# A change to a kernel

A Trainium2 kernel in raw Bass. Each change is traced through the code before it is run; then its result is given, and at the end why.

## The inputs

From the reference program:

~~~python
kernel_name = 'mk_xattn_ffn_d4_seqx_r4_a3c9ac'
~~~

The reference program's inputs, by name, type and shape:

~~~text
x: float32 [1, 2048, 256]
ctx_768: float32 [1, 1601, 192]
mask_BxS2_bf1: bool [1, 1601]
L0_xattn_Wq: float32 [256, 256]
L0_xattn_bq: float32 [256]
L0_xattn_Wkv: float32 [512, 192]
L0_xattn_bkv: float32 [512]
L0_xattn_Wo: float32 [256, 256]
L0_xattn_bo: float32 [256]
L0_ffn_gate_weight: float32 [16, 256]
L0_ffn_expert_up: float32 [16, 256, 128]
L0_ffn_expert_down: float32 [16, 128, 256]
L0_ffn_shared_up: float32 [256, 512]
L0_ffn_shared_down: float32 [512, 256]
L1_xattn_wq: float32 [256, 256]
L1_xattn_bq: float32 [256]
L1_xattn_wk: float32 [192, 256]
L1_xattn_bk: float32 [256]
L1_xattn_wv: float32 [192, 256]
L1_xattn_bv: float32 [256]
L1_xattn_wo: float32 [256, 256]
L1_xattn_bo: float32 [256]
L1_ffn_router_w: float32 [8, 256]
L1_ffn_w1: float32 [8, 1024, 256]
L1_ffn_b1: float32 [8, 1024]
L1_ffn_w2: float32 [8, 256, 1024]
L1_ffn_b2: float32 [8, 256]
L2_xattn_Wq: float32 [256, 256]
L2_xattn_bq: float32 [256]
L2_xattn_Wk: float32 [256, 192]
L2_xattn_bk: float32 [256]
L2_xattn_Wv: float32 [256, 192]
L2_xattn_bv: float32 [256]
L2_xattn_Wo: float32 [256, 256]
L2_xattn_bo: float32 [256]
L2_ffn_Wg: float32 [256, 8]
L2_ffn_bg: float32 [8]
L2_ffn_We: float32 [8, 256, 256]
L2_ffn_be: float32 [8, 256]
L3_xattn_Wq: float32 [256, 256]
L3_xattn_Wk: float32 [192, 256]
L3_xattn_Wv: float32 [192, 256]
L3_xattn_Wo: float32 [256, 256]
L3_ffn_router_w: float32 [256, 16]
L3_ffn_router_b: float32 [16]
L3_ffn_w_gate: float32 [16, 256, 352]
L3_ffn_w_up: float32 [16, 256, 352]
L3_ffn_w_down: float32 [16, 352, 256]
L3_ffn_sw_gate: float32 [256, 352]
L3_ffn_sw_up: float32 [256, 352]
L3_ffn_sw_down: float32 [352, 256]
~~~

## The kernel

This version passes the check below. Parts that the changes do not touch are left out, as marked.

~~~python
import concourse.bass as bass
from concourse import mybir
from contextlib import ExitStack
T, D, S, DC = 2048, 256, 1601, 192
P = 128
NT = T // P
Q = 512
NQ = T // Q
TPQ = Q // P
NK = (S + P - 1) // P
KREM = S - (NK - 1) * P
NG = 4
# ... lines 13 to 31 left out
class Count:
    def __init__(self, sem, n=0):
        self.sem, self.n, self.it, self.per, self.first = sem, n, None, 0, 0
    def loop(self, it, first, per):
        self.it, self.first, self.per, self.start = it, first, per, self.n
# ... lines 37 to 39 left out
    def step(self, more=1):
        self.n += more
    def at(self, back=0):
        v = self.n - back
        assert v > 0, self.sem
        return v if self.it is None or self.per == 0 else (self.it - self.first) * self.per + v
# ... lines 46 to 48 left out
def side_schedule(g, hpg, first, last, queries=False):
# ... lines 50 to 54 left out
    early = [("max", (g + 2) % NG, u, c) for u in range(half) for c in range(4)] if nxt2 else []
    jobs = late + early[:6] + ([("turn", (g + 1) % NG)] if nxt1 else []) + early[6:]
    spread = NK if nxt2 else NK - 3
    cut = chunk_of(len(jobs), spread) + [len(jobs)] * (NK - spread)
    slots = [jobs[cut[k]:cut[k + 1]] for k in range(NK)]
    if g == 0 and not first:
        for i in range(TPQ // 2):
            slots[8 + 2 * i].append(("out", i))
    if g == 0 and first and queries:
# ... lines 64 to 72 left out
def early_jobs(L, hpg):
    at = {0: dict(aggr=20, root=21, norm=22, turn=24, query=26, split=28, first=33, per=2),
          2: dict(aggr=16, root=17, norm=18, turn=20, query=22, split=25, first=30, per=3)}[L]
    jobs, slots = side_prologue(hpg), {}
    for n, job in enumerate(jobs):
        slots.setdefault(at["first"] + n // at["per"], []).append(job)
# ... lines 79 to 85 left out
def projection_order(L, part):
    keys, values = [("key", u) for u in range(8)], [("value", v) for v in range(NK)]
# ... lines 88 to 93 left out
LATE_VALUES = {1: range(4, 7), 2: range(7, 10), 3: range(10, NK)}
# ... lines 95 to 99 left out
        self.last, self.n = [None, None], 0
    def take(self, kind):
        buf, before = self.n % 2, self.last[self.n % 2]
# ... lines 103 to 105 left out
        self.last[buf] = (self.counts[kind].sem, self.counts[kind].n,
                          self.landed[kind][buf].sem, self.landed[kind][buf].n)
        return buf, before
def build(nc, A, out):
# ... lines 110 to 120 left out
    with ctx:
        def sb(name, shape, dt=f32, stack=ctx):
            return stack.enter_context(nc.sbuf_tensor(name, shape, dt))
        def sem(name):
            return ctx.enter_context(nc.semaphore(name))
        X = sb("x_res", [P, NT, D])
# ... lines 127 to 130 left out
        mask_u8 = sb("mask_u8", [P, NK], u8)
        mask_col = sb("mask_col", [P, NK])
# ... lines 133 to 144 left out
        stat = sb("stat", [P, NT, 6])
        mv = sb("mv", [P, NT, 2])
        rstd = sb("rstd", [P, NT])
        shift = sb("shift", [P, NT])
        WQ = sb("wq", [P, 2, D])
        BQ = sb("bq", [P, 2])
        BQS = sb("bq_scaled", [P, 2])
        WK0 = sb("wk0", [P, D])
        WK1 = sb("wk1", [DC - P + 1, D])
        WV0 = sb("wv0", [P, D])
        WV1 = sb("wv1", [DC - P + 1, D])
        WO = sb("wo", [P, NG // 2, D])
        BO = sb("bo", [P, D])
        first = ExitStack()
        with first:
            mask_row_u8 = sb("mask_row_u8", [1, S], u8, first)
        att = ExitStack()
        with att:
            PR = [sb(f"probs{i}", [P, 2, Q], f32, att) for i in range(4)]
            OS = [sb(f"o_sum{i}", [P, Q], f32, att) for i in range(2)]
            RD = sb("recip", [P, 16], f32, att)
            DEN = [sb(f"row_sum{i}", [32, 64], f32, att) for i in range(2)]
            RDX = [sb(f"recip_wide{i}", [P, Q], f32, att) for i in range(2)]
            OT = sb("o_t", [P, NG // 2, Q], f32, att)
            KS = sb("k_stack", [100, 16, S], bf16, att)
            V = sb("v", [P, NK, 512], f32, att)
            QS = [sb(f"q_stack{i}", [100, 4, Q], bf16, att) for i in range(4)]
            MX4 = [sb(f"mx4_{i}", [P, 16, 4], f32, att) for i in range(2)]
            MX = [sb(f"mx{i}", [P, 16], f32, att) for i in range(2)]
            MN = sb("m_neg", [16, P], f32, att)
            MR = sb("m_rest", [16, P], f32, att)
            MP = sb("m_part", [16, 4, P], bf16, att)
            QK = [sb(f"qk{i}", [P, Q], f32, att) for i in range(2)]
            QP = [sb(f"qk_part{i}", [P, 3, Q], bf16, att) for i in range(2)]
            XNC = sb("xn_chunk", [P, TPQ, D], f32, att)
            XNQ = [XNC[:]] + [PR[d][:].rearrange("p a (b n) -> p (a b) n", n=D) for d in range(1, NQ)]
        ln2 = ExitStack()
        with ln2:
            sb("skip_sums", [P, 4 * 2 * Q + 2 * Q + 2 * 64 + 16 + 2 * Q + NG // 2 * Q + Q], f32, ln2)
            sb("skip_keys", [100, 16, S], bf16, ln2)
            sb("skip_values", [P, NK, 512], f32, ln2)
            XN = sb("xn", [P, NT, D], f32, ln2)
        tab, rows_tab = ExitStack(), ExitStack()
        small, dense, routing, all_l1 = ExitStack(), ExitStack(), ExitStack(), ExitStack()
        def routing_buffers(tag, stack):
            b = dict(zip("prob sel masked".split(),
                         [sb(f"{n}_{tag}", [P, NT, 16], f32, stack) for n in "prob sel masked".split()]))
            b["turned"] = sb(f"turned_{tag}", [P, 2 * NT * 16], f32, stack)
            b["rank"], b["within"] = (b["turned"][:, i * NT * 16:(i + 1) * NT * 16].rearrange("p (t e) -> p t e", e=16)
                                      for i in range(2))
            if tag == "s":
                b["t4"] = [sb(f"t4_{tag}_{i}", [P, NT, 4], f32, stack) for i in range(6)]
            b["r1"] = sb(f"r1_{tag}", [P, NT], f32, stack)
            b["big"] = [sb(f"big_{tag}_{i}", [P, 16, 16], f32, stack) for i in range(2)]
            return b
        with tab:
            comb = sb("comb", [P, NT, 20], f32, tab)
            first_place = sb("first_place", [P, 16], f32, tab)
            B2 = sb("b2", [8, D], f32, tab)
            count_up = sb("count_up", [P, P], f32, tab)
            with small:
                WUS = [sb(f"w_up_s{i}", [P, 1024], f32, small) for i in range(2)]
                silu_ffn = ExitStack()
                with silu_ffn:
                    HTS = [sb(f"h_t_s{i}", [P, 1, Q], f32, silu_ffn) for i in range(2)]
                combT_small = sb("comb_t_s", [8, T], f32, small)
                routing_small = routing_buffers("s", small)
            rows_tab.__enter__()
            B2B = sb("b2_all", [P, 8 * D], f32, rows_tab)
            NE = sb("expert_tiles", [P, 8], f32, rows_tab)
            EB = sb("expert_begin", [P, 8], f32, rows_tab)
            EE = sb("expert_end", [P, 8], f32, rows_tab)
            TF = sb("tile_expert", [P, TILES], f32, rows_tab)
            TE = sb("tile_expert_i", [P, TILES], i32, rows_tab)
            TM = sb("tile_match", [P, TILES], f32, rows_tab)
# ... lines 220 to 273 left out
        s_xn = sem("s_xn")
# ... lines 275 to 300 left out
        s_pr = sem("s_pr")
# ... lines 302 to 311 left out
        s_sf = sem("s_sf")
# ... lines 313 to 369 left out
        def key_rows(k):
            return P if k < NK - 1 else KREM
# ... lines 372 to 380 left out
        def _(sp):
# ... lines 382 to 500 left out
            sp.dma_start(X[:, 0:TPQ, :], x_chunks[0]).then_inc(s_x0, 16)
# ... lines 502 to 504 left out
            for c in range(1, NQ):
                sp.dma_start(X[:, c * TPQ:(c + 1) * TPQ, :], x_chunks[c]).then_inc(s_in, 16)
# ... lines 507 to 524 left out
            sp.dma_start(mask_u8[:, 0:NK - 1], A["mask"][:, 0:P * (NK - 1)].rearrange("a (k p) -> p (a k)", p=P),
                         allow_slow_non_contiguous=True).then_inc(s_mask, 16)
            sp.dma_start(mask_u8[0:KREM, NK - 1:NK], A["mask"][:, P * (NK - 1):S].rearrange("a p -> p a"),
# ... lines 528 to 545 left out
            for L in range(4):
# ... lines 547 to 562 left out
                pairs = NK * a["hpg"] // 2
                def iteration(it, first, last):
                    for g in range(NG):
                        if not (first and g == 0):
                            pv.step(pairs)
                        if not (last and g > 0):
                            if not (first and g == 0):
                                sp.wait_ge(s_pv, pv.at())
                            if first:
                                wait_landed(qd)
                            load_queries(L, (it, 3) if g == 0 else (it + 1, g - 1), (g + 3) % 4)
                        if not (first and g == 0):
                            os_.step()
                            move_row_sums()
                            spread_reciprocals()
                        if L in AHEAD and first and g == 0:
                            for d in range(1, 3):
                                for m in range(2):
                                    store_query_parts(d, m)
                        if not (last and g == NG - 1):
                            store_max_rows(L, (g + 1) % NG)
                        if L in AHEAD and first and g == 0:
                            for m in range(2):
                                store_query_parts(3, m)
                iteration(0, True, False)
                for it in range(1, NQ - 1):
                    iteration(it, False, False)
                iteration(NQ - 1, False, True)
# ... lines 591 to 602 left out
                def store_normalized():
                    for c in range(NQ):
                        sp.wait_ge(s_xn, (NQ + 1) * L + c + 2)
                        sp.dma_start(x_rows.rearrange("(c t p) d -> c p t d", t=TPQ, p=P)[c],
                                     XN[:, c * TPQ:(c + 1) * TPQ, :]).then_inc(s_px, 16)
# ... lines 608 to 620 left out
                    def at(name):
                        return A[name][bass.ds(e, 1)].rearrange("a p x -> (a p) x")
# ... lines 623 to 659 left out
                elif L == 1:
# ... lines 661 to 685 left out
                else:
# ... lines 687 to 701 left out
                    def store_result(c):
                        sp.wait_ge(s_ix, ix0[L] + 2 * TPQ * (c + 1))
                        sp.dma_start(out.rearrange("(c t p) d -> c p t d", t=TPQ, p=P)[c],
                                     X[:, c * TPQ:(c + 1) * TPQ, :]).then_inc(s_out, 16)
# ... lines 706 to 717 left out
        def _(pool):
# ... lines 719 to 727 left out
            def normalize_chunk(d, into):
                for i in range(TPQ):
                    t = d * TPQ + i
                    last = pool.tensor_scalar(into[:, i, :], X[:, t, :], mv[:, t, 0:1], rstd[:, t:t + 1],
                                              ALU.subtract, ALU.mult)
                last.then_inc(s_xp, 1)
            def link(ins):
                n[0] += 1
                ins.then_inc(s_const, 1)
                pool.wait_ge(s_const, n[0])
            def masks():
                pool.wait_ge(s_mask, 3 * 16)
                link(pool.memset(mask_col[:], 0.0))
                for r, lo, hi in ((P, 0, NK - 1), (KREM, NK - 1, NK)):
                    link(pool.tensor_copy(mask_col[0:r, lo:hi], mask_u8[0:r, lo:hi]))
                    link(pool.tensor_scalar(mask_col[0:r, lo:hi], mask_col[0:r, lo:hi], 1.0, -MASKED,
                                            ALU.subtract, ALU.mult))
                link(pool.tensor_scalar(mask_row, mask_row_u8[:], 1.0, -MASKED, ALU.subtract, ALU.mult))
# ... lines 746 to 749 left out
            def split(qk, qp_, n, done):
                link(pool.tensor_tensor(qk[:, 0:n], qk[:, 0:n], qp_[:, 0, 0:n], ALU.subtract))
                link(pool.tensor_copy(qp_[:, 1, 0:n], qk[:, 0:n]))
                pool.tensor_tensor(qp_[:, 2, 0:n], qk[:, 0:n], qp_[:, 1, 0:n], ALU.subtract).then_inc(done, 1)
# ... lines 754 to 785 left out
            for L in range(4):
# ... lines 787 to 803 left out
                def divide_sums(g):
# ... lines 805 to 807 left out
                    if g % 2 == 0:
                        pool.tensor_tensor(pair, OS[0][:], RDX[0][:], ALU.mult).then_inc(s_ot, 1)
                    else:
                        link(pool.tensor_tensor(OS[1][:], OS[1][:], RDX[1][:], ALU.mult))
                        pool.tensor_tensor(pair, pair, OS[1][:], ALU.add).then_inc(s_ot, 1)
                def split_max_rows():
# ... lines 814 to 819 left out
                    link(pool.tensor_tensor(rest, neg, MP[0:4 * hpg, 1, :], ALU.subtract))
                    link(pool.tensor_copy(MP[0:4 * hpg, 2, :], rest))
                    pool.tensor_tensor(MP[0:4 * hpg, 3, :], rest, MP[0:4 * hpg, 2, :], ALU.subtract).then_inc(s_mp, 1)
# ... lines 823 to 846 left out
                if L < 3:
                    wa.step(16 * 5)
                    pool.wait_ge(s_wa, wa.at())
                    pool.wait_ge(s_xn, NQ * L + L + 1)
                    pool.wait_ge(s_xp, (NQ - 1) * (L + 1))
                    pool.wait_ge(s_const, n[0])
                    for t in range(NT):
                        last = pool.tensor_tensor(X[:, t, :], X[:, t, :], BO[:], ALU.add)
# ... lines 855 to 926 left out
                elif L == 3:
# ... lines 928 to 949 left out
        def _(act):
# ... lines 951 to 966 left out
            def root(lo=0, hi=NT):
                stat_c.step()
                act.wait_ge(s_stat, stat_c.at())
                act.activation(rstd[:, lo:hi], mv[:, lo:hi, 1], ACT.Sqrt).then_inc(s_std, 1)
# ... lines 971 to 1028 left out
            def normalize_ahead():
                act.wait_ge(s_rs, rs.at())
                for d in range(1, NQ):
                    for i in range(TPQ):
                        t = d * TPQ + i
                        last = act.activation(XNQ[d][:, i, :], X[:, t, :], ACT.Identity,
                                              bias=shift[:, t:t + 1], scale=rstd[:, t:t + 1])
                    last.then_inc(s_xp, 1)
            def early_part(at, n):
                if n == at["root"]:
                    root(0, TPQ)
# ... lines 1040 to 1044 left out
            for L in range(4):
# ... lines 1046 to 1050 left out
                if L == 0:
                    root(0, TPQ)
# ... lines 1053 to 1060 left out
                    root(TPQ, NT)
# ... lines 1062 to 1071 left out
                    xt.step()
                    act.wait_ge(s_xt, xt.at())
                    for half in range(2):
                        act.activation(xnT[:, half, d * Q:(d + 1) * Q], PS[:, half, :], ACT.Copy).then_inc(s_xtc, 1)
                    for m in range(2):
                        qj.step()
                        act.wait_ge(s_qj, qj.at())
                        buf = take("query")
                        for dst in (QK[buf][:], QP[buf][:, 0, :]):
                            last = act.activation(dst, PS[:, 2 + m, :], ACT.Identity, bias=BQS[:, m:m + 1], scale=scale)
                        last.then_inc(s_qe, 1)
                    if L == 0:
                        for n in LATE_VALUES[d]:
                            copy_values(0, n)
                pair = [0]
                def exps(k):
                    r = key_rows(k)
                    bias = mask_col if L == 3 else None
                    for j in range(npair):
                        b = pair[0] % 2
                        sc.step()
                        act.wait_ge(s_sc, sc.at())
                        if pv.n > 3:
                            act.wait_ge(s_pv, pv.at(3))
                        pv.step()
                        act.activation(PR[pair[0] % 4][0:r, :, :], PS[0:r, 2 * b:2 * b + 2, :], ACT.Exp,
                                       bias=mask_col[0:r, k:k + 1] if L == 3 else zero_col[0:r, :],
                                       scale=1.0).then_inc(s_pr, 1)
                        pair[0] += 1
                def copy_sums(g):
                    o.step(NK * npair)
                    act.wait_ge(s_pv, o.at())
                    if ot.n > 1:
# ... lines 1105 to 1112 stand in the diff
                                copy_sums((g - 1) % NG)
# ... lines 1114 to 1120 stand in the diff
                rl.step()
                act.wait_ge(s_rl, rl.at())
                act.activation(wide[:, :, dh:pw], RD[:, 0:TPQ * hpg].unsqueeze(2).to_broadcast([P, TPQ * hpg, dh]),
                               ACT.Copy).then_inc(s_rw, 1)
                act.activation(warm[:], zero_col[:], ACT.Sqrt)
                fence(act, fences)
# ... lines 1127 to 1133 stand in the diff
                LT = (routing_small if L in (0, 2) else routing_large)["turned"]
                act.activation(LT[:, 0:Q], PS[:, 5, :], ACT.Copy).then_inc(s_lt, 1)
                lc.step()
                act.wait_ge(s_lc, lc.at())
                act.activation(PB[:, :, 0:E], LG[:, :, 0:E], ACT.Sigmoid if L == 0 else ACT.Exp).then_inc(s_ex, 1)
                if L < 3:
                    copy_projections(L + 1, 0)
                if L == 2:
                    for c in range(NQ):
                        ctc.step()
                        act.wait_ge(s_ct, ctc.at())
                        act.activation(combT_small[:, c * Q:(c + 1) * Q], PS[0:8, c % 2, :], ACT.Copy).then_inc(s_ctc, 1)
                if L == 2:
                    dn.step(4 * NT)
                    at, _ = early_jobs(L, ATT[L + 1]["hpg"])
                    for n in range(4 * NT):
                        early_part(at, n)
                    root(TPQ, NT)
                elif L == 0:
                    at, _ = early_jobs(L, ATT[L + 1]["hpg"])
                    for n in range(len(dense_units(0))):
                        h.step()
                        act.wait_ge(s_h, h.at())
                        if dn.n > TPQ:
                            act.wait_ge(s_y, dn.at(TPQ))
                        dn.step(TPQ)
                        act.activation(HTS[n % 2][:, 0, :], PS[:, n % 2, :], ACT.Silu).then_inc(s_hr, 1)
                        early_part(at, n)
                    hr.step(len(dense_units(0)))
                    root(TPQ, NT)
                elif L == 1:
                    act.wait_ge(s_bt, 1)
                    act.activation(BT[:].rearrange("p i q -> p q i"),
# ... lines 1167 to 1184 left out
                    root(0, TPQ)
# ... lines 1186 to 1189 left out
                    root(TPQ, NT)
                    for n in range(7, NK):
# ... lines 1192 to 1220 left out
                            c.end(8)
                if L == 3:
                    fence(act, fences)
        @block.vector
        def _(dve):
            fences = [0]
            v = Count(s_v)
            std, xn = Count(s_std), Count(s_xn)
            kc, qc, kp, qp = Count(s_kc), Count(s_qc), Count(s_kp), Count(s_qp)
            tab_ready, bq = Count(s_tab), Count(s_bq)
            staged = Staging({"key": Count(s_kp), "query": Count(s_qp)},
                             {"key": [Count(s) for s in s_kd], "query": [Count(s) for s in s_qd]})
            sj, md = Count(s_sj), Count(s_md)
            os_ = Count(s_os)
            lg, ex = Count(s_lg), Count(s_ex)
            gl = Count(s_gl)
            by = Count(s_by)
            h, sg, dn, y, yf = Count(s_h), Count(s_sg), Count(s_y, Y_FREE), Count(s_y, Y_FREE), Count(s_yf, YF_FREE)
            sf, rs_in = Count(s_sf), Count(s_dn)
            yd = [Count(q) for q in s_yd]
            ix, yg = Count(s_ix), [Count(q) for q in s_yg]
            up, tr = Count(s_up), Count(s_tr)
            def link(ins):
                ins.then_inc(s_v, 1)
                v.step()
                dve.wait_ge(s_v, v.at())
            def variances(lo, hi):
                dve.wait_ge(s_v, v.at())
                for t in range(lo, hi):
                    last = dve.bn_aggr(mv[:, t, :], stat[:, t, :])
                link(last)
                dve.tensor_scalar(mv[:, lo:hi, 1], mv[:, lo:hi, 1], EPS, None, ALU.add).then_inc(s_stat, 1)
            def deviations(lo, hi):
# ... lines 1254 to 1262 stand in the diff
                dve.sem_inc(s_rs, 1)
            def normalized(c, into):
                for i in range(TPQ):
                    t = c * TPQ + i
                    last = dve.tensor_scalar(into[i], X[:, t, :], mv[:, t, 0:1], rstd[:, t:t + 1],
                                             ALU.subtract, ALU.mult)
# ... lines 1269 to 1277 stand in the diff
                    last = dve.tensor_tensor(tiles, tiles, XN[:, c * TPQ:(c + 1) * TPQ, :], ALU.add)
                if keep:
                    link(last)
            def normalize_chunk(c):
                normalized(c, [XNC[:, i, :] for i in range(TPQ)])
            def split(qk, parts, n, done):
                link(dve.tensor_tensor(qk[:, 0:n], qk[:, 0:n], parts[:, 0, 0:n], ALU.subtract))
                link(dve.tensor_copy(parts[:, 1, 0:n], qk[:, 0:n]))
                dve.tensor_tensor(parts[:, 2, 0:n], qk[:, 0:n], parts[:, 1, 0:n], ALU.subtract).then_inc(done, 1)
            fence(dve, fences)
            dve.wait_ge(s_x0, 16)
            for t in range(TPQ):
                last = dve.bn_stats(stat[:, t, :], X[:, t, :])
            link(last)
            variances(0, TPQ)
            deviations(0, TPQ)
            normalize_chunk(0)
            for n, kind in enumerate(FIRST_UNITS):
                buf, _ = staged.take(kind)
                if kind == "key":
                    kc.step()
                    dve.wait_ge(s_kc, kc.at())
                    u = FIRST_UNITS[:n].count("key")
                    split(QK[buf], QP[buf], min(Q, S - u * Q), s_kp)
                else:
                    qc.step()
                    dve.wait_ge(s_qc, qc.at())
                    split(QK[buf], QP[buf], Q, s_qp)
            dve.wait_ge(s_in, 3 * 16)
            for t in range(TPQ, NT):
                last = dve.bn_stats(stat[:, t, :], X[:, t, :])
            link(last)
            variances(TPQ, NT)
            deviations(TPQ, NT)
            shifts()
            def attention_jobs(L):
# ... lines 1314 to 1317 left out
                def side(job, it):
# ... lines 1319 to 1322 left out
                    if job[0] == "max":
                        _, g, u, c = job
                        ins = dve.reduce_max(MX4[g % 2][:, u, c:c + 1], PS[:, bank, 0:CK[c]], AX.X)
                        ins.then_inc(s_sf, 1)
                        if u == units - 1 and c == 3:
                            dve.wait_ge(s_sf, sf.at())
                            dve.reduce_max(MX[g % 2][:, 0:units], MX4[g % 2][:, 0:units, :], AX.X).then_inc(s_mx, 1)
                    elif job[0] == "turn":
                        neg, rest = MN[0:units, :], MR[0:units, :]
                        dve.tensor_scalar(neg, PS[0:units, bank, 0:P], -1.0, None, ALU.mult).then_inc(s_sf, 1)
                        dve.wait_ge(s_sf, sf.at())
                        dve.sem_inc(s_mn, 1)
                        if ahead[0]:
# ... lines 1336 to 1338 left out
                            link(dve.tensor_tensor(rest, neg, MP[0:units, 1, :], ALU.subtract))
                            link(dve.tensor_copy(MP[0:units, 2, :], rest))
                            dve.tensor_tensor(MP[0:units, 3, :], rest, MP[0:units, 2, :], ALU.subtract).then_inc(s_mp, 1)
                            md.step(16 * NG * NQ)
                    elif job[0] == "den":
                        odd = job[1] % 2
                        sums = PS[:, bank, :].rearrange("p (a w) -> p a w", w=pw)[:, :, dh - odd]
                        dve.reciprocal(RD[:, 0:nd], sums).then_inc(s_sf, 1)
                        dve.wait_ge(s_sf, sf.at())
                        dve.sem_inc(s_rl, 1)
                    elif job[0] == "spread":
                        pair = OT[:, job[1] // 2, :]
                        dve.wait_ge(s_ot, NG * NQ * (L + 1) - 1)
                        dve.tensor_tensor(OS[1][:], OS[1][:], PS[:, bank, :], ALU.mult).then_inc(s_sf, 1)
                        dve.wait_ge(s_sf, sf.at())
                        dve.tensor_tensor(pair, pair, OS[1][:], ALU.add).then_inc(s_ot, 1)
                    elif job[0] == "xturn":
                        _, d, half = job
                        dve.tensor_copy(xnT[:, half, d * Q:(d + 1) * Q], PS[:, bank, :]).then_inc(s_sf, 1)
                        if half == 1:
                            dve.wait_ge(s_sf, sf.at())
                            dve.sem_inc(s_xt, 1)
                    elif job[0] == "xquery":
# ... lines 1362 to 1364 left out
                        dve.tensor_scalar(QK[buf][:], PS[:, bank, :], scale, BQS[:, m:m + 1],
                                          ALU.mult, ALU.add).then_inc(s_sf, 1)
                        dve.wait_ge(s_sf, sf.at())
                        dve.sem_inc(s_qe, 1)
                    elif job[0] == "last":
                        t = (it - 1) * TPQ + 2 * job[1]
                        x = X[:, t:t + 2, :]
                        dve.tensor_tensor(x, x, PS[:, 2 * job[1]:2 * job[1] + 2, 0:D], ALU.add).then_inc(s_sf, 1)
                    else:
                        t = (it - 1) * TPQ + 2 * job[1]
                        x = X[:, t:t + 2, :].rearrange("p a d -> p (a d)")
                        dve.tensor_tensor(x, x, PS[:, bank, :], ALU.add).then_inc(s_sf, 1)
# ... lines 1377 to 1381 left out
                def sides(jobs, it):
                    for job in jobs:
                        sf.step()
# ... lines 1385 to 1388 left out
                qc.step()
                dve.wait_ge(s_qc, qc.at())
                split(QK[buf], QP[buf], Q, s_qp)
            for L in range(4):
                a = ATT[L]
                dh, pw, hpg, nsub = a["dh"], a["pw"], a["hpg"], a["nsub"]
                if L not in AHEAD:
                    for m in range(6 if L == 2 else 0):
                        staged.take("query")
                    if L == 0:
                        for u in range(4):
                            staged.take("key")
                        for m in range(6):
                            staged.take("query")
                    tab_ready.step(2)
                    dve.wait_ge(s_tab, tab_ready.at())
                    bq.step()
                    dve.wait_ge(s_bq, bq.at())
                    njob, ahead, sides, invert_row_sums = attention_jobs(L)
                    sides(side_prologue(hpg), 0)
                else:
                    njob, ahead, sides, invert_row_sums = early
                ahead[0] = False
                def iteration(it, first, last):
                    njob[0] = 0
                    for g in range(NG):
                        for k, slot in enumerate(side_schedule(g, hpg, first, last, L in AHEAD)):
                            if k == 4 and not (first and g == 0):
                                if L in AHEAD and first and g == 1:
                                    tab_ready.step()
                                    dve.wait_ge(s_tab, tab_ready.at())
                                invert_row_sums((g - 1) % NG)
                            sides(slot, it)
# ... lines 1422 to 1431 stand in the diff
                for it in range(1, NQ - 1):
                    iteration(it, False, False)
                iteration(NQ - 1, False, True)
                njob[0] = 0
                sides([("den", NG - 1), ("spread", NG - 1)] + [("last", i) for i in range(TPQ // 2)], NQ)
                dve.wait_ge(s_sf, sf.at())
                for t in range(NT - TPQ, NT):
                    last = dve.bn_stats(stat[:, t, :], X[:, t, :])
                link(last)
                fence(dve, fences)
                f = FFN[L]
                E, ft, topk = f["E"], f["ft"], f["topk"]
                rt = routing_small if L in (0, 2) else routing_large
                PB, SL, MK, RK, WI = (rt[n] for n in ("prob", "sel", "masked", "rank", "within"))
                if L in (1, 3):
                    SL = SELB
                R1, BIG, T4 = rt["r1"], rt["big"], rt.get("t4")
                normalize_tokens(L == 3)
                for u in range(8 if L < 3 else 0):
                    staged.take("key")
                gl.step({0: 6 * 16, 1: 32, 2: 16, 3: 0}[L])
                tab_ready.step()
                dve.wait_ge(s_tab, tab_ready.at())
                NB = TILES if L == 1 else 16 * CT
                nyt = [0]
                hjob = [0]
                def add_tile(t, e):
                    y.step()
                    dve.wait_ge(s_y, y.at())
                    if yf.n > 3:
                        dve.wait_ge(s_yf, yf.at(3))
                    yf.step()
                    b = 4 + nyt[0] % 4 if L == 3 else 2 + nyt[0] % 3
                    nyt[0] += 1
                    c = comb[:, t, e:e + 1]
                    dve.scalar_tensor_tensor(X[:, t, :], PS[:, b, 0:D], c, X[:, t, :], ALU.mult, ALU.add).then_inc(s_yf, 1)
                def shared_product():
# ... lines 1469 to 1480 left out
                    dve.tensor_tensor(HT[c % 2][0:rows, t, :], SG[p][0:rows, :],
                                      PS[0:rows, 2 * p + 1, :], ALU.mult).then_inc(s_hr, 1)
# ... lines 1483 to 1485 left out
                if L in (1, 3):
                    link(dve.tensor_reduce(COL[:, 0:1], tri_f[:], AX.X, ALU.add))
                    link(dve.tensor_scalar(COL[:, 1:2], COL[:, 0:1], -1.0, float(P), ALU.mult, ALU.add))
                    link(dve.tensor_scalar(COL[:, 0:1], COL[:, 1:2], -1.0, None, ALU.add))
                    dve.tensor_copy(tri[:], tri_f[:])
                    dve.tensor_scalar(THR[:], count_up[:, 0:16 * CT + 1], float(P), None, ALU.mult)
# ... lines 1492 to 1498 left out
                def rank(z, out_, n):
# ... lines 1500 to 1507 left out
                    for d in range(1, n):
# ... lines 1509 to 1514 left out
                        link(dve.tensor_tensor(back[:, :, d:n], back[:, :, d:n], now, ALU.subtract))
# ... lines 1516 to 1526 left out
                if L > 0:
                    link(dve.reduce_max(R1[:], l, AX.X))
                    if L == 1:
                        rank(l, rk, E)
                    dve.tensor_tensor(l, l, wide(R1), ALU.subtract).then_inc(s_lc, 1)
# ... lines 1532 to 1535 left out
                if L == 0:
# ... lines 1537 to 1551 left out
                    for i in range(4):
                        last = dve.tensor_tensor(m4[:, :, :, i], p4[:, :, :, i], T4[0][:], ALU.mult)
                    link(last)
                    rank(mk, rk, E)
                elif L >= 2:
                    link(dve.tensor_reduce(R1[:], pb, AX.X, ALU.add))
                    link(dve.reciprocal(R1[:], R1[:]))
                    link(dve.tensor_tensor(pb, pb, wide(R1), ALU.mult))
# ... lines 1560 to 1565 left out
                link(dve.tensor_tensor(pb, pb, sl, ALU.mult))
                link(dve.tensor_reduce(R1[:], pb, AX.X, ALU.add))
# ... lines 1568 to 1570 left out
                if L == 0:
                    link(dve.tensor_scalar(R1[:], R1[:], 2.5, None, ALU.mult))
                cb = comb[:, :, 0:E]
                if L in (0, 2):
                    dve.tensor_tensor(cb, pb, wide(R1), ALU.mult).then_inc(s_cb, 1)
                else:
                    link(dve.tensor_tensor(cb, pb, wide(R1), ALU.mult))
# ... lines 1578 to 1584 left out
                    if L == 3:
# ... lines 1586 to 1589 left out
                        link(dve.tensor_tensor(cb, cb, wi, ALU.mult))
                        link(dve.tensor_scalar(wi, wi, -1.0, -BEYOND, ALU.add, ALU.mult))
                        link(dve.tensor_tensor(pos, pos, wi, ALU.add))
                    else:
# ... lines 1594 to 1596 left out
                        link(dve.tensor_reduce(NE[:], big, AX.X, ALU.add))
                        big = BIG[0][:, 0:E, 0:E]
                        link(dve.tensor_tensor(big, NE[:].unsqueeze(1).to_broadcast([P, E, E]), less[:, 0:E, 0:E], ALU.mult))
                        link(dve.tensor_reduce(EB[:], big, AX.X, ALU.add))
                        link(dve.tensor_tensor(EE[:], EB[:], NE[:], ALU.add))
                        link(dve.tensor_scalar(EB[:], EB[:], float(P), None, ALU.mult))
                        link(dve.tensor_tensor(pos, counted[:, 0:NT], EB[:].unsqueeze(1).to_broadcast([P, NT, E]), ALU.add))
                    def place(r):
                        link(dve.scalar_tensor_tensor(mt, rk, float(r), pos, ALU.is_equal, ALU.mult))
                        link(dve.tensor_reduce(IP[r][:], mt, AX.X, ALU.add))
                    def weight(r):
                        link(dve.scalar_tensor_tensor(mt, rk, float(r), cb, ALU.is_equal, ALU.mult))
                        link(dve.tensor_reduce(WR[r][:], mt, AX.X, ALU.add))
                    def tile_of_place(r):
                        link(dve.tensor_tensor(GE[:, :, 0:NB + 1], IP[r][:].unsqueeze(2).to_broadcast([P, NT, NB + 1]),
                                               THR[:, 0:NB + 1].unsqueeze(1).to_broadcast([P, NT, NB + 1]), ALU.is_ge))
                        dve.tensor_tensor(HOTT[r][:, :, 2, 0:NB], GE[:, :, 0:NB], GE[:, :, 1:NB + 1], ALU.subtract)
                        link(dve.tensor_reduce(PT[:], GE[:, :, 1:NB + 1], AX.X, ALU.add))
                        link(dve.scalar_tensor_tensor(PW[:], PT[:], -float(P), IP[r][:], ALU.mult, ALU.add))
                    def hot_parts(r):
                        dve.tensor_tensor(HOTT[r][:, :, 0:2, 0:NB],
                                          HOTT[r][:, :, 2:3, 0:NB].to_broadcast([P, NT, 2, NB]),
                                          VALS[:].unsqueeze(3).to_broadcast([P, NT, 2, NB]), ALU.mult)
# ... lines 1620 to 1622 left out
                    def tiles_of_experts():
# ... lines 1624 to 1626 left out
                        link(dve.tensor_reduce(TF[:], tb, AX.X, ALU.add))
# ... lines 1628 to 1630 left out
                    def tokens_of_places():
# ... lines 1632 to 1635 left out
                        link(dve.scalar_tensor_tensor(tok, sums[:, 1], float(P), to, ALU.mult, ALU.add))
                        dve.tensor_scalar(un, tok, 0.0, BEYOND, ALU.is_equal, ALU.mult)
                        link(dve.scalar_tensor_tensor(to, sums[:, 2], float(T), tok, ALU.mult, ALU.add))
# ... lines 1639 to 1677 left out
                if L == 2:
                    for t in range(NT):
                        by.step()
                        dve.wait_ge(s_by, by.at())
                        dve.tensor_tensor(X[:, t, :], X[:, t, :], PS[:, 4 + t % 4, 0:D], ALU.add).then_inc(s_yf, 1)
                        yf.step()
                def fetched(L, lo, hi):
                    for t in range(lo, hi):
                        yg[t % RING].step(16)
                        dve.wait_ge(s_yg[t % RING], yg[t % RING].at())
                        for r in range(2):
# ... lines 1689 to 1691 left out
                            dve.scalar_tensor_tensor(X[:, t, :], YT[t % RING][:, r, :], WR[r][:, t:t + 1], X[:, t, :],
                                                     ALU.mult, ALU.add).then_inc(s_ix, 1)
                        if L == 1:
                            dve.wait_ge(s_ix, ix.at())
                            dve.bn_stats(stat[:, t, :], X[:, t, :]).then_inc(s_v, 1)
                            v.step()
                def add_unit(n):
                    e, c = dense_units(0)[n]
                    for i in range(TPQ):
                        t = c * TPQ + i
                        add_tile(t, 16 + e if e < 4 else e - 4)
                        if e == 19:
                            dve.wait_ge(s_yf, yf.at())
                            dve.bn_stats(stat[:, t, :], X[:, t, :]).then_inc(s_v, 1)
                            v.step()
                def add_pair(n):
# ... lines 1708 to 1710 left out
                    for k in range(2):
                        dve.wait_ge(s_yf, yf.at())
                        yf.step()
                        dve.scalar_tensor_tensor(X[:, t, :], PS[:, n % 4, k * D:(k + 1) * D],
                                                 comb[:, t, i * 2 + k:i * 2 + k + 1], X[:, t, :],
                                                 ALU.mult, ALU.add).then_inc(s_yf, 1)
                    if i == 3:
                        dve.wait_ge(s_yf, yf.at())
                        dve.bn_stats(stat[:, t, :], X[:, t, :]).then_inc(s_v, 1)
                        v.step()
                def early_part(at, n):
                    if n == at["aggr"]:
                        variances(0, TPQ)
                    if n == at["norm"]:
                        deviations(0, TPQ)
# ... lines 1726 to 1733 left out
                if L in (0, 2):
                    early = attention_jobs(L + 1)
                    at, slots = early_jobs(L, ATT[L + 1]["hpg"])
                    units = len(dense_units(L))
                    for n in range(units):
                        if L == 2:
                            add_pair(n)
                        early[2](slots.get(n, []), 0)
# ... lines 1742 to 1748 left out
                    variances(TPQ, NT)
                elif L == 1:
# ... lines 1751 to 1795 left out
                    variances(0, TPQ)
                    fetched(L, 4, 5)
                    deviations(0, TPQ)
# ... lines 1799 to 1804 left out
                    variances(TPQ, NT)
                    deviations(TPQ, NT)
                    shifts()
                else:
# ... lines 1809 to 1817 left out
                    def products(par):
                        for t, rows in enumerate(ft):
# ... lines 1820 to 1825 left out
                            dve.tensor_tensor(HT[par][0:rows, t, 0:CAP], SG[p][0:rows, 0:CAP],
                                              PS[0:rows, 2 * p + 1, 0:CAP], ALU.mult).then_inc(s_hr, 1)
# ... lines 1828 to 1844 left out
        def _(pe):
            fences = [0]
            mm = pe.matmul
            xn, xtc, wa, wk, wq = Count(s_xn), Count(s_xtc), Count(s_wa), Count(s_wk), Count(s_wq)
# ... lines 1849 to 1851 left out
            pr, use, cs, ot, sf, mx = Count(s_pr), Count(s_pr), Count(s_os), Count(s_ot), Count(s_sf), Count(s_mx)
# ... lines 1853 to 1860 left out
            def turn_chunk(bank, tile):
                xn.step()
                pe.wait_ge(s_xn, xn.at())
# ... lines 1864 to 1869 left out
            def turn_tokens():
                for c in range(NQ):
                    if c > 1:
                        pe.wait_ge(s_xtc, xtc.at(2))
                    turn_chunk(2 * (c % 2), lambda i: XN[:, c * TPQ + i, :])
# ... lines 1875 to 1944 left out
            def attention_jobs(L):
# ... lines 1946 to 1952 left out
                def side(job):
# ... lines 1954 to 1961 left out
                    elif job[0] == "turn":
                        mx.step()
                        pe.wait_ge(s_mx, mx.at())
                    elif job[0] == "den":
                        cs.step()
                        pe.wait_ge(s_os, cs.at())
                    elif job[0] == "spread":
                        rw.step()
                        pe.wait_ge(s_rw, rw.at())
                    elif job[0] in ("out", "last") and job[1] == 0:
                        ot.step(NG)
                        pe.wait_ge(s_ot, ot.at())
                    elif job[0] == "xturn" and job[2] == 0:
                        xp.step()
                        pe.wait_ge(s_xp, xp.at())
                    elif job[0] == "xquery":
                        pe.wait_ge(s_sf, turned[job[1]])
                    if njob[0] == 1:
                        if sf.n > 0:
                            pe.wait_ge(s_sf, sf.at(0))
                    elif not fresh:
                        if sf.n > 2:
                            pe.wait_ge(s_sf, sf.at(2))
                    sf.step()
# ... lines 1986 to 1990 left out
                    elif job[0] == "turn":
                        last = pe.transpose(PS[0:units, bank, 0:P], MX[job[1] % 2][:, 0:units], ident[:])
                    elif job[0] == "den":
                        for i in range(TPQ):
                            last = pe.transpose(PS[:, bank, i * P:(i + 1) * P], OS[1][:, i * P:(i + 1) * P], ident[:])
                    elif job[0] == "spread":
                        for i in range(TPQ):
                            last = pe.transpose(PS[:, bank, i * P:(i + 1) * P], RDX[1][:, i * P:(i + 1) * P], ident[:])
                    elif job[0] == "xturn":
# ... lines 2000 to 2002 left out
                        turned[d] = sf.n
                    elif job[0] == "xquery":
                        last = project_query(bank, job[1], job[2])
                    elif job[0] == "last":
# ... lines 2007 to 2030 left out
                def weigh(g, k):
                    r = key_rows(k)
                    for j in range(npair):
                        use.step()
                        pe.wait_ge(s_pr, use.at())
                        for i in range(2):
                            jj = 2 * j + i
                            last = mm(PS[pw * jj:pw * jj + pw, 4, :],
                                      V[0:r, k, (g * hpg + jj) * pw:(g * hpg + jj) * pw + pw],
                                      PR[used[0] % 4][0:r, i, :], start=k == 0, stop=k == NK - 1,
# ... lines 2041 to 2068 left out
            for L in range(4):
# ... lines 2070 to 2088 left out
                else:
                    njob, side, scores, weigh, turn_ahead, query_ahead = early
# ... lines 2091 to 2104 left out
                for n, job in enumerate(jobs):
                    side(job)
                    if n >= lead and n % every == every - 1 and behind:
# ... lines 2108 to 2110 left out
                        elif kind == "value":
                            project_value(0, u, u < 2)
                        elif kind == "turn":
# ... lines 2114 to 2120 left out
                def iteration(first, last):
                    njob[0] = 0
                    for g in range(NG):
                        if not (last and g > 0):
                            ql[(g + 3) % 4].step(7 * 16)
                        mr.step(16)
                        pe.wait_ge(s_mr, mr.at())
                        for k, slot in enumerate(side_schedule(g, hpg, first, last, L in AHEAD)):
                            for job in slot[:2]:
                                side(job)
                            cut = [2 + n for n in chunk_of(max(len(slot) - 2, 0), 2 * npair)]
                            for j in range(npair):
                                for i in range(2):
                                    scores(g, k, j, i)
                                    for job in slot[cut[2 * j + i]:cut[2 * j + i + 1]]:
                                        side(job)
                            if k == 0 and not (first and g == 0):
                                weigh((g - 1) % NG, NK - 1)
                            elif k > 0:
                                if k == 1 and not (first and g == 0):
                                    cs.step()
                                    pe.wait_ge(s_os, cs.at())
                                weigh(g, k - 1)
                iteration(True, False)
                for it in range(1, NQ - 1):
                    iteration(False, False)
                iteration(False, True)
                weigh(NG - 1, NK - 1)
# ... lines 2149 to 2289 left out
                if L in (0, 2):
                    early = attention_jobs(L + 1)
# ... lines 2292 to 2294 left out
                    for n in range(len(dense_units(L))):
# ... lines 2296 to 2303 left out
                        if n == at["first"]:
                            begin_maxima(L + 1)
                        for job in slots.get(n, []):
                            early[1](job)
# ... lines 2308 to 2311 left out
                elif L == 1:
# ... lines 2313 to 2509 left out
~~~

## The check

Each version is built for the chip and then run in the instruction-level simulator with its race detector on. The run must end, and the outputs must be finite and agree with the reference within bounds. A version can fail by a data race, a semaphore race, a deadlock, NaN or inf, wrong values, a read of memory that it has not written, or a refusal by the build. The simulator fills memory that was never written with NaN and refuses most reads of bytes that still belong to an earlier tile.

## Change 1, to the kernel above

~~~diff
--- before.py
+++ after.py
@@ -1105,8 +1105,10 @@
                         act.wait_ge(s_ot, ot.at(1))
                     ot.step()
                     act.activation(OS[g % 2][:], PS[:, 4, :], ACT.Copy).then_inc(s_os, 1)
-                def iteration(first):
+                def iteration(first, last=False):
                     for g in range(NG):
+                        if last and g == NG - 1:
+                            root(0, NT - TPQ)
                         for k in range(NK):
                             exps(k)
                             if k == 0 and not (first and g == 0):
@@ -1114,7 +1116,7 @@
                 iteration(True)
                 for it in range(1, NQ - 1):
                     iteration(False)
-                iteration(False)
+                iteration(False, True)
                 copy_sums(NG - 1)
                 wide = RDX[1][:].rearrange("p (a w) -> p a w", w=pw)
                 act.activation(wide[:, :, 0:dh], zero_col[:].unsqueeze(2).to_broadcast([P, TPQ * hpg, dh]), ACT.Copy)
@@ -1127,7 +1129,7 @@
                 f = FFN[L]
                 E, ft = f["E"], f["ft"]
                 PB = (routing_small if L in (0, 2) else routing_large)["prob"]
-                root()
+                root(NT - TPQ, NT)
                 copy_turned(range(NQ), 0)
                 lr.step()
                 act.wait_ge(s_lr, lr.at())
@@ -1254,9 +1256,26 @@
                 std.step()
                 dve.wait_ge(s_std, std.at())
                 link(dve.reciprocal(rstd[:, lo:hi], rstd[:, lo:hi]))
-            def statistics():
-                variances(0, NT)
-                deviations(0, NT)
+            def normalize_early(g, k):
+                early = NT - TPQ
+                if g == NG - 2:
+                    if k == 0:
+                        dve.wait_ge(s_sf, sf.at())
+                    if k < early:
+                        last = dve.bn_stats(stat[:, k, :], X[:, k, :])
+                        if k == early - 1:
+                            link(last)
+                    else:
+                        variances(0, early)
+                elif k == 1:
+                    deviations(0, early)
+                elif k >= NK - early // 2:
+                    for t in range(early - 2 * (NK - k), early - 2 * (NK - k) + 2):
+                        last = dve.tensor_scalar(XN[:, t, :], X[:, t, :], mv[:, t, 0:1], rstd[:, t:t + 1],
+                                                 ALU.subtract, ALU.mult)
+                    if t % TPQ == TPQ - 1:
+                        last.then_inc(s_xn, 1)
+                        xn.step()
             def shifts():
                 link(dve.scalar_tensor_tensor(shift[:, TPQ:NT], mv[:, TPQ:NT, 0], -1.0, rstd[:, TPQ:NT],
                                               ALU.mult, ALU.mult))
@@ -1269,9 +1288,9 @@
                 last.then_inc(s_xn, 1)
                 xn.step()
             def normalize_tokens(keep):
-                statistics()
-                for c in range(NQ):
-                    normalized(c, [XN[:, c * TPQ + i, :] for i in range(TPQ)])
+                variances(NT - TPQ, NT)
+                deviations(NT - TPQ, NT)
+                normalized(NQ - 1, [XN[:, t, :] for t in range(NT - TPQ, NT)])
                 for c in range(NQ if keep else 0):
                     dve.wait_ge(s_xn, xn.at(NQ - 1 - c))
                     tiles = X[:, c * TPQ:(c + 1) * TPQ, :]
@@ -1422,10 +1441,8 @@
                             if L in AHEAD and first and g == 0 and k == 0:
                                 deviations(TPQ, NT)
                                 dve.sem_inc(s_rs, 1)
-                            if last and g == NG - 1 and k < NT - TPQ:
-                                if k == 0:
-                                    dve.wait_ge(s_sf, sf.at())
-                                dve.bn_stats(stat[:, k, :], X[:, k, :])
+                            if last and g >= NG - 2:
+                                normalize_early(g, k)
                 iteration(0, True, False)
                 if L < 3:
                     dve.wait_ge(s_bo, L + 1)
~~~

### Trace

1. The diff, hunk by hunk.
   - ACT `iteration(first, last=False)`: adds `root(0, NT - TPQ)` before group 3 of the last iteration. Touches `s_stat`, `s_std`, `mv`, `rstd`.
   - ACT call: `iteration(False, True)`.
   - ACT after attention: `root()` becomes `root(NT - TPQ, NT)`.
   - DVE: `statistics` is replaced by `normalize_early(g, k)`. Touches `stat`, `mv`, `rstd`, `X`, `XN`, `s_sf`, `s_xn`, `s_v`, `s_stat`, `s_std`.
   - DVE `normalize_tokens`: normalizes only tokens 12 to 15.
   - DVE `iteration`: calls `normalize_early` when `last and g >= NG - 2`; the old `bn_stats` in group 3 go.

2. Constants: NT = 2048/128 = 16, TPQ = 4, NQ = 4, NK = (1601+127)//128 = 13, `early` = 12.
   - Group 2: k=0 waits on `s_sf`; k=0..11 issue `bn_stats` of tokens 0..11, with k=11 linked; k=12 calls `variances(0, 12)`.
   - Group 3: k=1 calls `deviations(0, 12)`. The range `k >= 13 - 6 = 7` writes tokens: k=7 gives 12-12=0 and 1, k=8 gives 2 and 3, k=10 gives 6 and 7, k=12 gives 10 and 11.
   - Increments of `s_xn` come at t=3 (k=8), t=7 (k=10), t=11 (k=12). That is three, plus one from `normalized(NQ - 1, ...)`, so four as before.
   - The count is consistent with `s_xn, (NQ + 1) * L + c + 2` on SP.

3. Are tokens 0..11 of `X` final at group 2 of iteration 3? The residual adds write `t = (it - 1) * TPQ + 2 * job[1]`, so iteration 3 writes 8..11. They sit in group 0 (`if g == 0 and not first`), slots 8 and 10. The wait `dve.wait_ge(s_sf, sf.at())` at group 2, k=0 comes after those jobs and covers them. Tokens 12..15 are added by the `last` jobs after the loop. This closes.

4. Can the new ACT wait deadlock? `root(0, 12)` waits on the `s_stat` increment of `variances(0, 12)`, which DVE issues at group 2, k=12.
   - DVE reaches it after the group 2 side jobs, which PE issues among the scores of group 2.
   - Those need the group 2 exps, which ACT has already issued ahead of `root`.
   - `invert_row_sums(1)` needs the `copy_sums` of group 2's k=0, also earlier on ACT.
   - DVE then waits on `s_std` at group 3, k=1, after ACT has what it needs.
   
   No printed wait forms a cycle. Counts pair too: two `variances` calls with two `root` calls, and two `deviations` calls.

5. Operands: `bn_stats`, `bn_aggr`, Sqrt and `tensor_scalar` have the same engines and SBUF operands as before, all starting at partition 0. The scalars `mv[:, t, 0:1]` and `rstd[:, t:t + 1]` are linked before use: `link(last)` in `variances`, and the linked reciprocal in `deviations`. This closes.

6. `XN` is now written while attention still runs. Where does it lie? `first` has been closed, so `att` and then `ln2` open at the same base. Per partition, `att` up to `OT`:
   - `PR` 4×2×512×4 = 16384
   - `OS` 2×2048 = 4096
   - `RD` 16×4 = 64
   - `DEN` 2×256 = 512
   - `RDX` 2×2048 = 4096
   - `OT` 2×512×4 = 4096
   
   The sum is 29248 bytes.
   
   `skip_sums` has 4096 + 1024 + 128 + 16 + 1024 + 1024 + 512 = 7824 floats = 31296 bytes. The difference is the trailing `+ Q`: 2048 bytes. `skip_keys` and `skip_values` have the shapes of `KS` and `V`. So `XN` begins 2048 bytes after `QS[0]` begins.

7. Overlap by token. Each `QS[i]` is 4×512×2 = 4096 bytes, from offset 4096·i after `V`. Token t of `XN` is at 2048 + 1024·t.
   - Tokens 0, 1: [2048, 4096), in `QS[0]`.
   - Tokens 2..5: [4096, 8192), `QS[1]`.
   - Tokens 6..9: [8192, 12288), `QS[2]`.
   - Tokens 10, 11: [12288, 14336), the first half of `QS[3]`, heads 0 and 1.
   
   A small common alignment pad would not move a 2048-byte offset out of `QS[3]`.

8. Which group reads which `QS`? SP loads `(it, 3) if g == 0 else (it + 1, g - 1)` into `(g + 3) % 4`. Group 3 therefore goes to buffer 3 and group g-1 to buffer g-1. The matching PE count is `ql[(g + 3) % 4].step(7 * 16)`. So `scores(3, k, j, i)` uses `QS[3]` for every k from 0 to 12; the body of `scores` is left out, but the loads name this buffer for this group.

9. Are tokens 0..9 ordered after the reads of `QS[0..2]`? ACT issues `root(0, 12)` after all group 2 exps, each behind `act.wait_ge(s_sc, sc.at())`. DVE's `deviations(0, 12)` waits on that Sqrt. Every score of groups 0 to 2 has then finished. That closes for these ten tokens.

10. Are tokens 10 and 11 ordered after the reads of `QS[3]`? The same wait says nothing of group 3: `root` stands before `exps(0)` of that group.
    - The later DVE waits in group 3 are those of `invert_row_sums(2)` at k=4 and of any side jobs.
    - `nxt2` is tested for the group two ahead; in the last iteration's group 3 no such group remains (its defining line is left out). Then `spread = NK - 3 = 10`, and `[len(jobs)] * (NK - spread)` leaves slots 10, 11 and 12 empty.
    - `normalize_early(3, 12)` itself has no wait before its `tensor_scalar`.
    
    So the latest PE event DVE can have seen belongs to slot 9 or earlier, while PE's matmuls of k=10, 11 and 12 still read heads 0 and 1 of `QS[3]`.

11. Does timing or a fence save it? The `fence(dve, fences)` that used to stand before all `XN` writes is after the loop, so it now covers tokens 12..15 only. The Trainium skill states that engines run in parallel and that unsynchronized access to the same memory is a hazard; semaphores alone order them. DVE's write of tokens 10 and 11 is unordered with PE's reads. DVE has little work in group 3, while PE is paced by the exps, so the write would likely land early and also spoil scores.

12. Remaining place: `mv` and `rstd` of tokens 0..11 are rewritten in the last iteration. Of their printed readers for the first normalization, `normalize_ahead` and Pool's `normalize_chunk` precede the query loads that this iteration consumes. No fault shows there.

13. Weighing: counts, waits and operands hold. The fault is an SBUF write-after-read between DVE writing `XN[:, 10:12, :]` and PE reading `QS[3]` in the final key tiles of group 3 of the last iteration. Nothing orders the two on any schedule, and it occurs in layer 0 already. Corrupted scores would follow, but the detector should report the race first. Forecast: a data race.

Verdict before the run: it fails with a data race (chance of passing: 5 in 100).

### Result

The version failed with a data race.

~~~text
RaceCondition: Single-core race (core 0)
WRITE(xn) without proper synchronization with prior op READ(q_stack3) which is PE instruction #2727, but this WRITE is only synchronized with PE instructions through #2718.
Prior Instruction I-25433 :  PE Matmult wait:S[s_pr]>=393 out=[dt.float32@ps_set:[[4096, 128], [1, 512]]] in=[dt.bfloat16@q_stack3_set:[[2048, 100], [1, 512]], dt.bfloat16@k_stack_set+19468:[[25616, 100], [1, 128]]] start_tensor_calc=True stop_tensor_calc=True tile_size=(128, 128) tile_position=(0, 0) 
Current Instruction I-12234 : DVE TensorScalarPtr out=[dt.float32@xn_set+2560:[[4096, 128], [1, 256]]] in=[dt.float32@x_res_set+2560:[[4096, 128], [1, 256]], dt.float32@mv_set+20:[[32, 128], [1, 1]], dt.float32@rstd_set+10:[[16, 128], [1, 1]]] op0=AluOpType.subtract reverse0=False op1=AluOpType.mult reverse1=False apply_transpose=False is_tensor_scalar_addr=False is_scalar_tensor_tensor=False is_tensor_tensor_scan=False negate_second_output=False 
~~~

## Trying a fix

Step 10 found it: `xn_set+2560` is token 10 at 256 floats each, and PE #2727 reads `q_stack3` beyond #2718, the last PE instruction DVE is ordered after. The repair must move tokens 10 and 11 behind `fence(dve, fences)`, with their `s_xn` increment still before chunk 3's.

~~~diff
--- before.py
+++ after.py
@@ -1289,4 +1289,5 @@
                 xn.step()
             def normalize_tokens(keep):
+                normalize_early(NG - 1, NK - 1)
                 variances(NT - TPQ, NT)
                 deviations(NT - TPQ, NT)
@@ -1442,5 +1443,5 @@
                                 deviations(TPQ, NT)
                                 dve.sem_inc(s_rs, 1)
-                            if last and g >= NG - 2:
+                            if last and g >= NG - 2 and (g, k) != (NG - 1, NK - 1):
                                 normalize_early(g, k)
                 iteration(0, True, False)
~~~

Tokens 0 to 9 stay early and touch only `QS[0]` to `QS[2]`, whose reads the Sqrt wait covers. Tokens 10 and 11 follow the fence, as all `XN` writes did before. `s_xn` still rises four times, chunk by chunk. The remaining risk is a consumer for which the early increments of chunks 0 and 1 now come too soon, such as PE's `turn_tokens` on banks that the `last` jobs use; a PE fence there is likely. Chance of passing: 86 in 100.

The patched version passed the check.

The run confirms that, once tokens 10 and 11 are written after the fence, the check is clean, so the early increments of chunks 0 and 1 bring no fault there; it was not run on a chip. The patch cures the fault and gives up the overlap for those two tokens. "The repair must move tokens 10 and 11" is too strong: a DVE wait at k=12 on group 3's exps, or another start for `XN`, are places too. The forecast's PE fence was a guess. The body of `fence` is among the left-out lines, so that it covers PE's reads of `QS[3]` rests on the passing run, not on printed code.

## Why change 1 failed

The deciding rule is the Trainium skill's overview of the architecture: engines run in parallel and only semaphores order them, so unsynchronized access to one memory is a hazard. In the starting kernel the `XN` writes of this phase came after the loop and `fence(dve, fences)`, which protected the query stacks that `XN` overlaps. A chip is exposed to spoiled scores (not run).

The trace in hindsight. The forecast was right. Steps 7 and 10 decided it, and they hold. The message names key tile 2, since 19468 is 12 × 1601 + 256, where step 10 took k=10 to 12 as the reads certain to be uncovered; tile 2 lies within its bound of "slot 9 or earlier". The flag falls on token 10 with none on 0 to 9, and the patched version, which keeps those ten early, passed; both bear out step 9. The wait of 393 fits layer 0, whose last group starts after 390 exps, as step 13 expected. Step 10 used the left-out definition of `nxt2`, step 8 the left-out body of `scores`, and step 12 weighed only the printed readers. Step 11's timing remark was a guess.

To carry over. When a write into a buffer that aliases another scope's buffers is moved ahead of a fence, compute byte offsets per tile and match each overlap with the last reader that a wait covers.
